# A change to a kernel

A Trainium2 kernel in raw Bass. Each change is traced through the code before it is run; then its result is given, and at the end why.

## The inputs

From the reference program:

~~~python
kernel_name = 'mk_gnn_resnorm_d1_gnn_r32_89f8e5'
_drawn_inputs = setup_inputs
def setup_inputs(seed: int=0):
    np.random.seed(seed)
    _w = jnp.asarray
    def _rec_inputs():
        import jax
        import jax.numpy as jnp
        _gk = jax.random.key(seed)
        x = -0.0002117 + 1 * jax.random.normal(jax.random.fold_in(_gk, 1), (10000, 512), jnp.float32)
        src = jax.random.randint(jax.random.fold_in(_gk, 2), (10000,), 0, 10000, jnp.int32)
        dst = jnp.minimum((10000 * jax.random.uniform(jax.random.fold_in(_gk, 3), (10000,)) ** 2.0).astype(jnp.int32), 9999)
        _o = jnp.argsort(dst, stable=True)
        src = src[_o]
        dst = dst[_o]
        return (x, src, dst)
    x, src, dst = _rec_inputs()
    def _L0_gnn_setup():
        import jax, jax.numpy as jnp
        import numpy as np
        from functools import partial
        N_NODES = 50000
        N_EDGES = 5000
        D = 512
        N_LAYERS = 8
        LN_EPS = 1e-05
        def _layer_norm(x, g, b):
            mu = jnp.mean(x, axis=-1, keepdims=True)
            var = jnp.mean(jnp.square(x - mu), axis=-1, keepdims=True)
            return (x - mu) * jax.lax.rsqrt(var + LN_EPS) * g + b
        key = jax.random.key(seed)
        ks = jax.random.split(key, 4)
        features = jax.random.normal(ks[0], (N_NODES, D), dtype=jnp.float32)
        src = jax.random.randint(ks[1], (N_EDGES,), 0, N_NODES, dtype=jnp.int64)
        dst = jax.random.randint(ks[2], (N_EDGES,), 0, N_NODES, dtype=jnp.int64)
        Ws = jax.random.normal(ks[3], (N_LAYERS, D, D), dtype=jnp.float32) * (1.0 / np.sqrt(D))
        bs = jnp.zeros((N_LAYERS, D), dtype=jnp.float32)
        ln_g = jnp.ones((N_LAYERS, D), dtype=jnp.float32)
        ln_b = jnp.zeros((N_LAYERS, D), dtype=jnp.float32)
        return {'features': features, 'src': src, 'dst': dst, 'Ws': Ws, 'bs': bs, 'ln_g': ln_g, 'ln_b': ln_b}
    _L0_gnn_all = _L0_gnn_setup()
    _L0_gnn_in = {k: v for k, v in _L0_gnn_all.items() if k in ('Ws', 'bs', 'ln_g', 'ln_b')}
    del _L0_gnn_all
    return {'x': x, 'src': src, 'dst': dst, 'L0_gnn_Ws': _L0_gnn_in['Ws'], 'L0_gnn_bs': _L0_gnn_in['bs'], 'L0_gnn_ln_g': _L0_gnn_in['ln_g'], 'L0_gnn_ln_b': _L0_gnn_in['ln_b']}
def setup_inputs(seed=0):
    import zlib
    import numpy as np
    out = dict(_drawn_inputs(seed))
    spreads = {'L0_gnn_bs': (0.0, 0.1), 'L0_gnn_ln_g': (1.0, 0.2), 'L0_gnn_ln_b': (0.0, 0.1)}
    factors = {}
    for name, (base, spread) in spreads.items():
        noise = np.random.default_rng([zlib.crc32(name.encode()), seed]).standard_normal(out[name].shape)
        drawn = base * np.exp(spread * noise) if base else spread * noise
        out[name] = jnp.asarray(drawn.astype(out[name].dtype))
    for name, factor in factors.items():
        out[name] = (out[name] * factor).astype(out[name].dtype)
    return out
~~~

## The kernel

This version passes the check below. Parts that the changes do not touch are left out, as marked.

~~~python
import concourse.bass as bass
from concourse import mybir
from contextlib import ExitStack
N = 10000
E = 10000
D = 512
LAYERS = 8
EPS = 1e-5
P = 128
KB = D // P
ET = P - 1
NE = 80
NR = 80
PADDED = NR * P
GS = 5
SC = 8
RUN = 32
RUNS = 3
CR = RUN * P
UN = 2 * GS
# ... lines 21 to 28 left out
ROWS = PADDED + 1024
NT = NE + UN
TRIO = 3
# ... lines 32 to 44 left out
LC = LAYERS - 1
FAC_STEPS = 8
KINDS = 5
# ... lines 48 to 62 left out
def build(nc, x, src, dst, dst_prev, dst_row, Ws, bs, ln_g, ln_b, out):
    hbufs = [nc.dram_tensor(f"h_rows{i}", (ROWS, D), f32).ap() for i in range(2)]
    rank_d = nc.dram_tensor("node_rows", (P, NR), i32).ap()
    coef_d = nc.dram_tensor("row_factors", (KINDS, LC, SLACK + RUNS * CR), f32).ap()
    vec_d = nc.dram_tensor("row_vectors", (LAYERS, 2 * KINDS, D), f32).ap()
    abc_d = nc.dram_tensor("variance_terms", (LC, 3), f32).ap()
    outs_d = nc.dram_tensor("out_degrees", (PADDED, COLS), f32).ap()
    ctx = ExitStack()
    with ctx:
        def sb(n, s, d=f32):
            return ctx.enter_context(nc.sbuf_tensor(n, s, d))
        def sem(n):
            return ctx.enter_context(nc.semaphore(n))
        agg_t = sb("agg_t", [P, KB, PADDED])
        with nc.sbuf_tensor("dst_low_digits", [P, (NE - HT) // G, P, G], bf16) as kept_digits:
            dst_lo_a = kept_digits
        w_all = sb("w_all", [P, 2, KB, D], f32r)
        w_hi, w_lo = w_all[:, 0, :, :], w_all[:, 1, :, :]
        w_raw = sb("w_raw", [P, 2, D])
        b_rows = sb("b_rows", [P, D], f32r)
        b_raw = w_raw
        with nc.sbuf_tensor("rows", [P, UN, D], f32) as gathered:
# ... lines 85 to 94 stand in the diff
        co_fac_t = sb("constant_factors", [P, TRIO, P], f32r)
        iota = sb("iota", [P, P])
        ones_w = sb("ones_w", [P, P], f32r)
        negm = sb("negm", [2, 1])
        idx = sb("idx", [P, 2, NT + UN], i32)
        idx_now, idx_h = idx[:, 0, :], idx[:, 1, :]
        idx_f = idx[:, 0, 0:NR]
        by_tile = sb("by_tile", [P, 2, NT + AHEAD])
        wgt, rel = by_tile[:, 0, :], by_tile[:, 1, :]
        q0 = sb("q0", [1, NT], i32)
        lay_t = sb("lay_t", [1, LAYERS], i32)
        at_t = sb("at_t", [1, 6], i32)
        slot = sb("slot", [P, UN + 2], i32)
        quads_t = slot[0:1, UN:UN + 2]
        small = sb("small", [P, 25])
        stats = small[:, 0:12].rearrange("p (a b) -> p a b", b=6)
        mv = small[:, 12:16].rearrange("p (a b) -> p a b", b=2)
        var, rstd, mhalf, zcol = small[:, 16:18], small[:, 18:20], small[:, 20:21], small[:, 21:25]
        ps_g = ctx.enter_context(nc.psum_tensor("ps_a", [P, GS, KB, P], f32))
        ps_a = [ps_g[:, i, :, :] for i in range(GS)]
        ps_y = [ctx.enter_context(nc.psum_tensor(f"ps_y{i}", [P, D], f32)) for i in range(2)]
        ps_z = ctx.enter_context(nc.psum_tensor("ps_z", [P, D], f32))
        ps_l = [ps_g[:, 2 * i:2 * i + 2, :, :].rearrange("p a k n -> p (a k n)") for i in range(2)]
# ... lines 118 to 124 stand in the diff
        def view(flat, shape, d):
            if d is not f32:
                flat = flat.bitcast(d)
            if len(shape) == 3:
                flat = flat.rearrange("p (a b) -> p a b", b=shape[2])
            if len(shape) == 4:
                flat = flat.rearrange("p (a b c) -> p a b c", b=shape[2], c=shape[3])
            if len(shape) == 5:
                flat = flat.rearrange("p (a b c d) -> p a b c d", b=shape[2], c=shape[3], d=shape[4])
            return flat
        def words(shape, d):
            size = 1
            for n in shape[1:]:
                size *= n
            return size * (2 if d is bf16 else 4) // 4
        def part(shape, d=f32):
            n = words(shape, d)
            flat = agg_t[:, :, :].rearrange("p k n -> p (k n)")[0:shape[0], Space.at:Space.at + n]
            Space.at += n
            return view(flat, shape, d)
        def lent(home, at, shape, d=f32):
            return view(home[0:shape[0], at:at + words(shape, d)], shape, d)
        w_raw_f = w_raw[:, :, :].rearrange("p a n -> p (a n)")
        rows_f = rows[:, :, :].rearrange("p a n -> p (a n)")
# ... lines 149 to 153 left out
        ramp = lent(w_raw_f, 0, [P, P, G], bf16)
        zero_row = part([P, D])
# ... lines 156 to 165 left out
        ones_r = lent(rows_f, 0, [P, NC * P])
        outs, ins = part([NR, P]), part([NR, P])
        outs_c = lent(rows_f, NC * P, [NR, P, COLS])
        w_ring = [rows[:, 6 + n, :] for n in range(4)]
# ... lines 170 to 173 left out
        only, mixed, plain = part([NR, P]), part([NR, P]), part([NR, P])
# ... lines 175 to 178 left out
        before = part([NR, NC])
# ... lines 180 to 184 left out
        dtab = lent(rows_f, NC * P + P * COLS, [P, NE, COLS])
# ... lines 186 to 191 left out
        is_new, into, order = part([P, NE]), part([P, NE]), part([P, NE])
        cut = part([P, 2])
# ... lines 194 to 199 left out
        p_b, p_g, p_z = [part([LC, D]) for _ in range(3)]
        Space.at = spot
        Space.at = spot - 2 * words([P, 2, CE], bf16)
        v_hi = part([LC, 3, D], f32r)
        Space.at = spot
        v_lo = lent(rows_f, NC * P, [LC, 3, D], f32r)
        c_cols = part([P, KB, LC * 9])
        b_stats, b_mv, b_var, b_rstd = part([LC, 6]), part([LC, 2]), part([LC, 1]), part([LC, 1])
        u_stats, u_mv = part([LC, 3, 6]), part([LC, 3, 2])
        abc = part([LC, 3])
# ... lines 210 to 217 left out
        over = Space.at
# ... lines 219 to 221 left out
        after, Space.at = Space.at, spot
        src_hi_t = part([NR, NE * P], bf16)
        src_lo_t = part([P, NE * P], bf16)
        spot = Space.at = max(after, Space.at)
        dst_hi_t = part([NR, NE * P], bf16)
        dst_lo_t = part([P, NE * P], bf16)
        after, Space.at = Space.at, spot
        put_hi, put_lo = part([P, 2 * CT // G, NR, G], bf16), part([P, 2 * CT // G, P, G], bf16)
        put_v = part([P, 2 * CT // G, 7, NR, G], bf16)
        assert Space.at <= after
        assert after <= KB * PADDED, after
        Space.at = spot
        sum_p, sum_n = part([P, 2, P, G], bf16), part([P, 2, RUNS * RUN, G], bf16)
        sum_v = part([P, 2, 3, RUNS * RUN, G], bf16)
        assert Space.at <= after
        Space.at = over
        cls, scans = part([NR, NC, P]), part([NR, NC, P])
# ... lines 239 to 245 stand in the diff
        col_sum, col_scan, pos = [part([P, NC, NE]) for _ in range(3)]
        l_v, l_g, l_p = part([LC, 3, D]), part([LC, D]), part([LC, D])
        l_u, l_b = l_v[:, 0, :], l_v[:, 1, :]
        assert Space.at <= over + words([P, NE, NR + P], bf16), (Space.at, over)
        def dst_low(pack):
            return (dst_lo_a, pack) if pack < (NE - HT) // G else (dst_lo_z, pack - (NE - HT) // G)
        GX = 4
        Space.at = (GX - 1) * PADDED + (NR // GX - 1) * D
        f_stats, f_mean = part([P, FS, 6]), part([P, 2 * FS, 2])
        f_var, f_rstd, f_shift = part([P, 2 * FS]), part([P, 2 * FS]), part([P, 2 * FS])
        assert GX == KB and Space.at <= KB * PADDED
        def final_rows(t, n):
            at = t // GX * D
            return agg_t[0:n, t % GX, at:at + D]
        prm_in = sem("parameters_in")
        bst_ok = sem("bias_stats_made")
        z_ok = sem("constant_rows_normalised")
# ... lines 263 to 276 left out
        q_step = sem("pool_count_steps")
        ends_ok = sem("edge_ends_made")
        lay_ok = sem("layer_counts_made")
        q0_ok = sem("first_columns_made")
        rank_ok = sem("node_rows_made")
        rank_st = sem("node_rows_stored")
        rank_in = sem("node_rows_in")
        w0_in = sem("first_weights_in")
        ss_hot = sem("sum_one_hots_made")
        ss_sel = sem("sum_weights_made")
        ss_mm = sem("sums_added")
        ss_done = sem("constant_sums_made")
        vari_ok = sem("row_variances_made")
        sqrt_ok = sem("row_roots_made")
        fac_ok = sem("row_factors_made")
        fac_step = sem("row_factor_steps")
        fh_ok = sem("row_factors_high_made")
        fl_ok = sem("row_factors_low_made")
        vh_ok = sem("row_vectors_high_made")
        vl_ok = sem("row_vectors_low_made")
        fac_st = sem("row_factors_stored")
        fill_st = sem("row_factors_filled")
        co_in = sem("constant_factors_in")
        co_pe = sem("constant_products_done")
        co_h = sem("constant_gelu_done")
        co_st = [sem(f"constant_rows_stored{k}") for k in range(TRIO)]
        co_tick = sem("constant_ticks")
        hot_ok = sem("one_hots_made")
        hist_ok = sem("histograms_done")
        turn_ok = sem("one_hots_turned")
        turned = sem("turned_one_hots_kept")
        val_ok = sem("lookup_values_ready")
        lk_ok = sem("lookup_rows_out")
        lk_ev = sem("lookup_rows_copied")
        mk_ok = sem("lookup_rows_masked")
        rd_ok = sem("lookup_rows_summed")
        fl_ev = sem("lookup_sums_kept")
        sc_in = sem("flagged_one_hots_made")
        sc_ok = sem("flagged_chunk_added")
        sums_ok = sem("row_sums_made")
        pre_ok = sem("prefix_done")
# ... lines 318 to 334 left out
        h_clear = sem("h_cleared")
        prev_in = sem("dst_prev_in")
        tick = sem("pool_ticks")
        g_in = [sem(f"rows_gathered{k}") for k in range(UN)]
# ... lines 339 to 383 left out
        def layer_counts(eng, L, earlier=None):
            word = eng.value_load(lay_t[0:1, L:L + 1], min_val=0, max_val=(1 << 21) - 1)
            pairs = within(word & 255, 0, NR // 2 - PAIRS_MIN) + PAIRS_MIN
            its = within((word >> 8) & 255, 0, NE // UN - ITS_MIN) + ITS_MIN
            trios = within(word >> 16, 0, N // (TRIO * P) + 1 - TRIOS_MIN) + TRIOS_MIN if L > 0 else 0
# ... lines 389 to 391 left out
        def place(eng, n, most):
            return eng.value_load(at_t[0:1, n:n + 1], min_val=SLACK if n in (2, 3) else 0, max_val=most)
        def tile_at(first, group, size):
            return within(first + group * size, 0, NT - size)
        def column(eng, t, first_row):
            row = eng.value_load(q0[0:1, bass.ds(t, 1)], min_val=SLACK, max_val=ROWS)
            return within(row - first_row, 0, PADDED - P)
        def trio_row(rb, g):
            return within(rb - (g + 1) * (TRIO * P), 0, SLACK + PADDED - TRIO * P)
        def both(factors):
            return factors.bitcast(f32r).unsqueeze(0).to_broadcast([2, KINDS, TRIO * P])
# ... lines 403 to 412 left out
        def _(sp):
# ... lines 414 to 417 left out
            for tile, table in ((p_b, bs), (p_g, ln_g), (p_z, ln_b)):
                sp.dma_start(tile, table[0:LC, :]).then_inc(prm_in, 16)
# ... lines 420 to 423 left out
            for n in range(2):
                sp.dma_start(coef_d[n * 3:n * 3 + 2, :, 0:SLACK].rearrange("a l (b n) -> (a l) b n", b=2),
                             b_rows[32:32 + 2 * LC, 0:SLACK // 2].bitcast(f32).unsqueeze(1).to_broadcast([2 * LC, 2, SLACK // 2]))\
                  .then_inc(fill_st, 16)
            sp.dma_start(coef_d[2, :, :].rearrange("l (p n) -> p l n", n=P),
                         ones_w[0:(SLACK + RUNS * CR) // P, :].bitcast(f32).unsqueeze(1).to_broadcast([(SLACK + RUNS * CR) // P, LC, P]))\
              .then_inc(fill_st, 16)
            def clear(h):
                sp.dma_start(h.rearrange("(a p) n -> p a n", p=P),
                             zero_row.unsqueeze(1).to_broadcast([P, ROWS // P, D])).then_inc(h_clear, 16)
# ... lines 434 to 439 left out
            for n in range(4, KB * LC):
# ... lines 441 to 444 left out
            sp.wait_ge(u_mm, KB * LC)
# ... lines 446 to 449 left out
            for n in (0, 3):
                kinds = min(3, KINDS - n)
                sp.dma_start(vec_d[1:LAYERS, n:n + kinds, :], v_hi[:, 0:kinds, :].bitcast(f32)).then_inc(vec_st, 16)
            sp.wait_ge(vl_ok, 1)
            for n in (0, 3):
                kinds = min(3, KINDS - n)
                sp.dma_start(vec_d[1:LAYERS, KINDS + n:KINDS + n + kinds, :], v_lo[:, 0:kinds, :].bitcast(f32)).then_inc(vec_st, 16)
            sp.wait_ge(us_ok, 2)
            sp.dma_start(abc_d, abc).then_inc(ab_st, 16)
            sp.wait_ge(ab_st, 16)
            sp.dma_start(abc_b, abc_d.partition_broadcast(P)).then_inc(ab_in, 16)
            sp.wait_ge(lay_ok, 1)
            chunks = place(sp, 5, RUNS)
            sp.sem_inc(fac_st, 16)
            with sp.Fori(0, chunks) as c:
                for n, made_ok, halves in ((0, fh_ok, fac_hi), (3, fl_ok, fac_lo)):
                    sp.wait_ge(made_ok, c * 2 + 2)
                    sp.sem_inc(sp_tick, 1)
                    sp.dma_start(coef_d[n:n + 2, :, bass.ds(c * CR + SLACK, CR)].rearrange("k l (p n) -> p (k l) n", n=RUN),
                                 halves.bitcast(f32).rearrange("p k l n -> p (k l) n")).then_inc(fac_st, 16)
            sp.wait_ge(fac_st, chunks * 32 + 16)
            sp.sem_inc(sp_tick, 1)
            sp.wait_ge(fill_st, 48)
            sp.wait_ge(vec_st, 64)
            sp.wait_ge(h_clear, 32)
            sp.wait_ge(lay_ok, 1)
            sp.wait_ge(q0_ok, 1)
            rb = place(sp, 3, ROWS)
            qb = place(sp, 2, ROWS)
            def weights(L, q):
                sp.wait_ge(w_ok, done(L * KB + q - 1))
                if q == 0:
                    sp.wait_ge(b_ok, done(L))
                sp.dma_start(w_raw[:, q % 2, :], Ws[L, q * P:(q + 1) * P, :]).then_inc(raw_in[q % 2], 16)
            counts = layer_counts(sp, 0)
            for L in range(LAYERS):
                pairs, its, _, pb, ib, _ = counts
                base = pb * 2
                first_row = rb if L > 0 else qb
                if L > 0:
                    for q in range(2, KB):
                        weights(L, q)
                    sp.wait_ge(w_ok, done(L * KB + KB - 1))
                    sp.dma_start(b_raw[0:2, 0, :], bs[L, :].partition_broadcast(2)).then_inc(b_in, 16)
                sp.wait_ge(agg_ok, done(ib * UN + its * UN))
                sp.sem_inc(sp_tick, 1)
                sp.dma_start(gam, ln_g[L, :].partition_broadcast(P)).then_inc(gb_in, 16)
                sp.dma_start(bet, ln_b[L, :].partition_broadcast(P)).then_inc(gb_in, 16)
                if L + 1 < LAYERS:
                    counts = layer_counts(sp, L + 1, counts)
                if L + 1 < LAYERS:
                    for q in range(2):
                        weights(L + 1, q)
                    with sp.Fori(0, pairs) as pair:
                        c = pair * 2
                        for k in range(2):
# ... lines 506 to 508 left out
                            sp.dma_start(hbufs[L % 2][bass.ds(within(first_row + (c + k) * P, 0, ROWS - P), P), :], made[k])\
# ... lines 510 to 513 left out
            def load(q):
                sp.dma_start(agg_t[:, :, bass.ds(q * D, D)],
                             x[bass.ds(q * D, D), :].rearrange("(k p) n -> p k n", p=P)).then_inc(x_in, 16)
# ... lines 517 to 526 left out
            at = (QUADS - 1) * D
            for k in range(FULL % GX):
                sp.dma_start(agg_t[:, k, at:at + D], x[at + k * P:at + k * P + P, :]).then_inc(x_in, 16)
# ... lines 530 to 535 left out
        def _(pool):
# ... lines 537 to 563 left out
            def link(ins):
                steps[0] += 1
                ins.then_inc(q_step, 1)
                pool.wait_ge(q_step, steps[0])
# ... lines 568 to 570 left out
            link(g.tensor_tensor(b_rstd, b_var, mhalf[0:LC, :], ALU.pow))
# ... lines 572 to 605 left out
            scaled(at_f[:, 4:5], at_f[:, 1:2], (SC - 1) / 2, SC)
# ... lines 607 to 626 left out
            for n, size, extra in ((0, 2 * P, 1), (1, UN * ET, 0), (2, TRIO * P, 0)):
# ... lines 628 to 642 left out
            link(g.tensor_scalar(quad_f[:, 0:1], quad_f[:, 0:1], float(QUADS - 2), None, ALU.min))
            link(g.tensor_copy(quads_t, quad_f))
            g.engine_nop().then_inc(lay_ok, 1)
            pool.wait_ge(w0_in, 16 * KB)
            for n in range(KB):
                pool.wait_ge(wh_ok, n + 1)
                g.tensor_tensor(w_lo[:, n, :], w_ring[n], w_hi[:, n, :].bitcast(f32), ALU.subtract).then_inc(w_ok, 1)
            pool.wait_ge(vh_ok, 1)
            pool.wait_ge(deg_ok, 1)
            g.tensor_tensor(v_lo, l_v, v_hi.bitcast(f32), ALU.subtract).then_inc(vl_ok, 1)
            pool.wait_ge(vec_st, 64)
            pool.wait_ge(w_ok, done(KB))
            def turn(L, table, ib, group, landed=None):
                i = ib * UN + group * UN
                for k in range(UN):
                    if k % GS == 0:
                        pool.wait_ge(ix_ok, ib * 2 + group * 2 + (L * 2 + k // GS + 1))
# ... lines 660 to 667 stand in the diff
                     .then_inc(g_in[k], 16)
            def load_factors(L, n):
                own = coef_d[:, L - 1, bass.ds(trio_row(rb, n), TRIO * P)]
                g.dma_start(co_fac.rearrange("r a n -> r (a n)"), both(own)).then_inc(co_in, 16)
            def sum_stage(L, table, its, ib, pb, constants):
                landed = None
                if L > 0:
                    with pool.Fori(1, constants[0]) as n:
                        pool.wait_ge(co_pe, (constants[1] + n) * TRIO)
                        pool.sem_inc(tick, 1)
                        load_factors(L, n)
                    stored(pb * 2)
                    landed = constants[0] + constants[1]
                with pool.Fori(0, its) as group:
                    turn(L, table, ib, group, landed)
            def low(j, c, k):
                pool.wait_ge(hi_ok, done(j + 1))
                pool.sem_inc(tick, 1)
                g.tensor_tensor(s_lo[:, k, :, :], agg_t[:, :, bass.ds(c * P, P)], s_hi[:, k, :, :].bitcast(f32),
                                ALU.subtract).then_inc(lo_ok, 1)
            def inverse(j, k):
                pool.wait_ge(mv_ok, done(j + 1))
                pool.sem_inc(tick, 1)
# ... lines 691 to 699 left out
                    for k in range(2):
                        low(base + c + k + 2, c + k + 2, k)
                        inverse(base + c + k, k)
                inverse(base + nb - 2, 0)
                inverse(base + nb - 1, 1)
            def stored(n):
                for k in range(2):
                    pool.wait_ge(h_st[k], 16 + n * 8)
                    pool.sem_inc(tick, 1)
            counts, rb = layer_counts(pool, 0), place(pool, 3, ROWS)
            for L in range(LAYERS):
                pairs, its, trios, pb, ib, cb = counts
                sum_stage(L, hbufs[(L - 1) % 2] if L > 0 else x, its, ib, pb, (trios, cb))
                if L + 1 < LAYERS:
                    counts = layer_counts(pool, L + 1, counts)
                if L + 1 < LAYERS:
                    pool.wait_ge(agg_ok, done(ib * UN + its * UN))
                    pool.sem_inc(tick, 1)
                    pool.wait_ge(sel_ok, ib * UN + its * UN + (L + 1) * AHEAD)
                    pool.sem_inc(tick, 1)
                    g.dma_start(co_vec, vec_d[L + 1, :, :].bitcast(f32r)).then_inc(co_in, 16)
                    load_factors(L + 1, 0)
                w_stage(pairs, pb)
            g.engine_nop().then_inc(lo_ok, 2)
            stored(pb * 2 + pairs * 2)
            pool.wait_ge(rank_in, 16)
            def gather(t, n):
                if t >= FS:
                    pool.wait_ge(f_sum, t - FS + 1)
                g.indirect_dma_start(out=rows[0:n, t % FS, :], out_offset=None, in_=hbufs[(LAYERS - 1) % 2][:, :],
                                     in_offset=bass.IndirectOffsetOnAxis(ap=idx_f[0:n, t:t + 1], axis=0))\
                 .then_inc(hf_in[t % FS], 16)
            for t, n in TILES[0:FS]:
                gather(t, n)
            for q, (first, last) in enumerate(GROUPS):
                for t, n in TILES[first + FS:last + FS]:
                    gather(t, n)
                own = places(q)
                pool.wait_ge(f_ve, q + 1)
                g.tensor_tensor(f_rstd[:, own], f_var[:, own], mhalf[:, :].to_broadcast([P, own.stop - own.start]),
                                ALU.pow).then_inc(f_rs, 1)
        @block.vector
        def _(dve):
# ... lines 743 to 746 left out
            def link(ins):
                steps[0] += 1
                ins.then_inc(v_step, 1)
                dve.wait_ge(v_step, steps[0])
# ... lines 751 to 1029 left out
                link(v.tensor_copy(pieces[:, 2 + n, :], look[:, KEPT[LEVELS + 2 + n], :]))
            for c in range(CH):
                k = c % 2
                if c >= 2:
                    dve.wait_ge(put_ok, c - 1)
                own = slice(c * CT, c * CT + CT)
                packs = slice(k * CT // G, (k + 1) * CT // G)
                for hot, n, digits in ((put_lo, 1, P), (put_hi, 0, NR)):
                    form = [P, CT // G, digits, G]
                    v.tensor_tensor(hot[:, packs, :, :], ramp[:, 0:digits, :].unsqueeze(1).to_broadcast(form),
                                    packed(spot_b[:, n, own]).unsqueeze(2).to_broadcast(form), ALU.is_equal)\
                     .then_inc(v_step, 1)
                steps[0] += 2
                dve.wait_ge(v_step, steps[0])
                for h in range(CT // G):
                    form = [P, 7, NR, G]
                    mine = slice(c * CT + h * G, c * CT + h * G + G)
                    v.tensor_tensor(put_v[:, packs.start + h, :, :, :],
# ... lines 1048 to 1053 stand in the diff
            v.tensor_copy(new_b, new_i).then_inc(news_ok, 1)
            link(v.tensor_copy(got_w.rearrange(flat), ps_f[1][:, 0:3 * NE]))
            link(v.tensor_copy(pieces[:, 4:7, :], got_w))
            link(v.tensor_scalar(got_i[:, 1, :], got_i[:, 1, :], 1, None, ALU.logical_shift_right))
            dve.wait_ge(rank_st, 16)
            for index, n in ((idx_now, 0), (idx_h, 2)):
                link(v.scalar_tensor_tensor(index[:, 0:NE], got_i[:, n, :], float(P), got_i[:, n + 1, :],
                                            ALU.mult, ALU.add))
            def select(i, k):
                return v.tensor_scalar(sel[:, k % GS, :], iota[:, :], rel[:, bass.ds(i, 1)], wgt[:, bass.ds(i, 1)],
                                       ALU.is_equal, ALU.mult)
# ... lines 1065 to 1074 stand in the diff
            link(v.tensor_tensor(wgt[:, 0:NE], got_w[:, 0, :], got_w[:, 2, :], ALU.add))
            dve.wait_ge(rel_ok, 1)
            link(v.tensor_copy(rel[:, 0:NE], ps_f[2][:, 0:NE]))
            link(v.tensor_copy(sum_q[:, 0:NE], ps_f[3][:, 0:NE]))
            link(v.tensor_tensor_scan(scan_q, ones[:, 0:NT], sum_q, 0.0, ALU.mult, ALU.add))
            link(v.tensor_tensor(scan_q, scan_q, sum_q, ALU.subtract))
            link(v.tensor_scalar(past_q, iota[:, 0:NT], cut[:, 0:1], float(SLACK), ALU.is_ge, ALU.add))
            link(v.tensor_tensor(q0[:, :], scan_q[0:1, :], past_q[0:1, :], ALU.add))
            v.tensor_copy(at_t[0:1, 2:3], q0[0:1, bass.ds(first_tile, 1)]).then_inc(q0_ok, 1)
            dve.wait_ge(q0_ok, 1)
            qb = place(dve, 2, ROWS)
            link(v.scalar_tensor_tensor(target, past_q[:, 0:NE], float(-SLACK), scan_q[:, 0:NE], ALU.add, ALU.add))
            link(v.tensor_tensor(got_i[:, 0, :], target, rel[:, 0:NE], ALU.add))
            link(v.tensor_scalar(got_i[:, 1, :], got_i[:, 0, :], 5, P - 1, ALU.logical_shift_right, ALU.bitwise_and))
            link(v.tensor_copy(spot_b[:, 0, :], got_i[:, 1, :]))
# ... lines 1090 to 1096 stand in the diff
                    dve.wait_ge(ss_mm, done(group * 2 + (h - 1)))
                    dve.sem_inc(dve_tick, 1)
                    for hot, n, digits in ((sum_p, 0, P), (sum_n, 1, RUNS * RUN)):
                        form = [P, digits, G]
                        v.tensor_tensor(hot[:, h, :, :], ramp[:, 0:digits, :],
                                        spot_b[:, n, own].unsqueeze(1).to_broadcast(form), ALU.is_equal).then_inc(ss_hot, 1)
                    dve.wait_ge(ss_hot, group * 4 + (h * 2 + 2))
                    form = [P, 3, RUNS * RUN, G]
                    v.tensor_tensor(sum_v[:, h, :, :, :], sum_n[:, h, :, :].unsqueeze(1).to_broadcast(form),
                                    pieces[:, 4:7, own].unsqueeze(2).to_broadcast(form), ALU.mult).then_inc(ss_sel, 1)
            dve.wait_ge(ss_done, 1)
            cols = RUNS * RUN
            link(v.tensor_copy(row_s, ps_f[0][:, 0:cols]))
            for n in range(1, 3):
# ... lines 1111 to 1117 stand in the diff
                made_steps = [0]
                def step(ins):
                    made_steps[0] += 1
                    ins.then_inc(fac_step, 1)
                    dve.wait_ge(fac_step, c * FAC_STEPS + made_steps[0])
                each = row_s[:, bass.ds(c * RUN, RUN)].unsqueeze(1).to_broadcast(form)
                dve.wait_ge(fac_st, c * 32 + 16)
                dve.sem_inc(dve_tick, 1)
                step(v.tensor_tensor(vari, each, term(0), ALU.mult))
                step(v.tensor_tensor(vari, vari, term(1), ALU.add))
                step(v.tensor_tensor(vari, vari, each, ALU.mult))
                step(v.tensor_tensor(vari, vari, term(2), ALU.add))
                v.tensor_scalar(vari, vari, EPS, None, ALU.max).then_inc(vari_ok, 1)
                dve.wait_ge(sqrt_ok, c + 1)
                step(v.reciprocal(root, root))
                step(v.tensor_tensor(work, root, root, ALU.mult))
                step(v.tensor_tensor(work, work, vari, ALU.mult))
# ... lines 1135 to 1139 left out
                for n, factor in ((1, root), (0, vari)):
                    dve.wait_ge(fh_ok, c * 2 + (2 - n))
                    dve.sem_inc(dve_tick, 1)
                    v.tensor_tensor(fac_lo[:, n, :, :], factor, fac_hi[:, n, :, :].bitcast(f32), ALU.subtract).then_inc(fl_ok, 1)
                assert made_steps[0] == FAC_STEPS
            def first_tiles(L):
                for half in range(2):
                    if L > 0:
                        indices(L, first_mixed + half * GS, half)
                tile = first_mixed if L > 0 else first_tile
                for k in range(AHEAD - 1):
                    select(tile + k, k).then_inc(sel_ok, 1)
            def zero_tail(at):
                v.tensor_copy(agg_t[:, :, bass.ds(at * P, 2 * P)],
                              zcol[:, :].unsqueeze(2).to_broadcast([P, KB, 2 * P])).then_inc(v_tail, 1)
            def sum_stage(L, its, pb, ib, nb, constants):
# ... lines 1156 to 1159 left out
                v.memset(agg_t[:, :, 0:1], 0.0).then_inc(zero_ok, 1)
                if L == 0:
# ... lines 1162 to 1164 left out
                    v.tensor_copy(agg_t[:, :, bass.ds(within(rb - qb, 0, PADDED - 1), 1)], zcol[:, :].unsqueeze(2)).then_inc(zero_ok, 1)
                tile, first_row = (first_mixed, rb) if L > 0 else (first_tile, qb)
                def tiles():
                    with dve.Fori(0, its) as group:
                        t = tile_at(tile, group, UN)
                        i = ib * UN + group * UN
                        for k in range(UN):
# ... lines 1172 to 1176 left out
                            col = agg_t[:, :, bass.ds(r0, 1)]
                            v.tensor_tensor(col, ps_a[k % GS][:, :, 0:1], col, ALU.add).then_inc(edge_ok, 1)
                            if k % GS == GS - 1:
                                indices(L, t + k // GS * GS + UN, k // GS)
# ... lines 1181 to 1197 left out
                if L > 0:
# ... lines 1199 to 1202 left out
                    dve.wait_ge(co_pe, (cb + trios) * TRIO)
                    dve.sem_inc(dve_tick, 1)
                select(tile + AHEAD - 1, AHEAD - 1).then_inc(sel_ok, 1)
                if L > 0:
                    dve.wait_ge(co_h, done((cb + trios) * TRIO))
                    dve.sem_inc(dve_tick, 1)
                tiles()
                if L + 1 < LAYERS:
                    dve.wait_ge(ix_ok, ib * 2 + its * 2 + (L * 2 + 2))
                    dve.wait_ge(sel_ok, ib * UN + its * UN + (L + 1) * AHEAD)
                    dve.sem_inc(dve_tick, 1)
                    first_tiles(L + 1)
            def centre(j, k):
# ... lines 1216 to 1223 left out
                v.scalar_tensor_tensor(ps_t[k], ps_y[k][:, :], mv[:, k, 0:1], gam,
                                       ALU.subtract, ALU.mult).then_inc(t_ok, 1)
            def scale(j, k):
                dve.wait_ge(t_ok, done(j + 1))
                dve.sem_inc(dve_tick, 1)
                dve.wait_ge(rs_ok, done(j + 1))
                v.scalar_tensor_tensor(ps_t[k], ps_t[k], rstd[:, k:k + 1], bet,
                                       ALU.mult, ALU.add).then_inc(u_ok, 1)
            def w_stage(L, pairs, pb):
                base, nb = pb * 2, pairs * 2
                dve.wait_ge(gb_in, (L + 1) * 32)
                dve.sem_inc(dve_tick, 1)
                centre(base, 0)
                with dve.Fori(0, pairs - 1) as pair:
                    j = base + pair * 2
                    for k in range(2):
                        centre(j + k + 1, 1 - k)
                        scale(j + k, k)
                scale(base + nb - 2, 0)
                centre(base + nb - 1, 1)
# ... lines 1244 to 1252 stand in the diff
                if L + 1 < LAYERS:
                    counts = layer_counts(dve, L + 1, counts)
                w_stage(L, pairs, pb)
            def add(t, n):
                dve.wait_ge(hf_in[t % FS], 16 * (t // FS + 1))
                own = final_rows(t, n)
                v.tensor_tensor(own, own, rows[0:n, t % FS, :], ALU.add).then_inc(f_sum, 1)
            def spread(t, n):
                dve.wait_ge(f_sum, t + 1)
                v.bn_stats(f_stats[0:n, t % FS, :], final_rows(t, n)).then_inc(f_st, 1)
            def mean(t, n):
                dve.wait_ge(f_st, t + 1)
                v.bn_aggr(f_mean[0:n, t % (2 * FS), :], f_stats[0:n, t % FS, :]).then_inc(f_mv, 1)
            def shift(q):
                own = places(q)
                dve.wait_ge(f_rs, q + 1)
                v.scalar_tensor_tensor(f_shift[:, own], f_mean[:, own, 0], -1.0, f_rstd[:, own],
# ... lines 1270 to 1285 left out
        def _(act):
# ... lines 1287 to 1289 left out
            for k in range(TRIO):
                act.sem_inc(co_st[k], 16)
# ... lines 1292 to 1306 left out
            def turn(m):
# ... lines 1308 to 1310 left out
                a.activation(table[:, m // 2 * D:m // 2 * D + D], ps_z[0:rows_n, :], ACT.Copy).then_inc(sturned, 1)
# ... lines 1312 to 1315 left out
            a.activation(c_cols.rearrange("p k (l n) -> p k l n", n=9)[:, :, :, 0],
                         ps_z[:, 0:KB * LC].rearrange("p (k l) -> p k l", l=LC), ACT.Copy).then_inc(cz_ok, 1)
            for q in range((LEVELS + 1) * CH, LOOKUPS * CH):
                if q == (LEVELS + 2) * CH:
                    act.wait_ge(u_mm, KB * LC)
                    act.wait_ge(lb_in, 48)
                    a.activation(l_u, ps_z[0:LC, :], ACT.Copy).then_inc(u_ev, 1)
# ... lines 1323 to 1334 left out
            act.wait_ge(lay_ok, 1)
            act.wait_ge(q0_ok, 1)
            chunks = place(act, 5, RUNS)
            with act.Fori(0, chunks) as c:
                act.wait_ge(vari_ok, c + 1)
                act.sem_inc(act_tick, 1)
                act.wait_ge(fac_st, c * 32 + 16)
                act.sem_inc(act_tick, 1)
                a.activation(root, vari, ACT.Sqrt).then_inc(sqrt_ok, 1)
                for n, factor in ((1, root), (0, vari)):
                    act.wait_ge(fac_ok, c * 2 + (2 - n))
                    act.sem_inc(act_tick, 1)
                    a.activation(fac_hi[:, n, :, :], factor, ACT.Copy).then_inc(fh_ok, 1)
# ... lines 1348 to 1351 left out
            first_tile, first_mixed = place(act, 0, NE), place(act, 1, NE)
            qb, rb = place(act, 2, ROWS), place(act, 3, ROWS)
            def constant_trio(L, n, g):
                row = trio_row(rb, g)
                def store(k):
                    hold(co_h, done(n * TRIO + k + 1))
                    act.dma_start(hbufs[L % 2][bass.ds(row + k * P, P), :], co_out[:, k, :]).then_inc(co_st[k], 16)
                for k in range(TRIO):
                    hold(co_pe, n * TRIO + k + 1)
                    hold(co_st[k], n * 16 + 16)
                    a.activation(co_out[:, k, :], ps_co[k], ACT.Gelu).then_inc(co_h, 1)
                    if k > 0:
                        store(k - 1)
                store(TRIO - 1)
# ... lines 1366 to 1368 left out
            def sum_stage(L, its, pb, ib):
# ... lines 1370 to 1372 left out
                tile, first_row = (first_mixed, rb) if L > 0 else (first_tile, qb)
                with act.Fori(0, its) as group:
                    t = tile_at(tile, group, UN)
                    for k in range(UN):
                        i = ib * UN + group * UN
# ... lines 1378 to 1380 left out
                        a.activation(agg_t[:, :, bass.ds(r0 + 1, P - 1)], ps_a[k % GS][:, :, 1:P], ACT.Copy)\
                         .then_inc(ev_ok, 1)
            def high(j, c, k):
                hold(y_ok, done(j - 1))
                a.activation(s_hi[:, k, :, :], agg_t[:, :, bass.ds(c * P, P)], ACT.Copy).then_inc(hi_ok, 1)
# ... lines 1386 to 1392 left out
            def w_stage(L, pairs, its, pb, ib):
# ... lines 1394 to 1396 left out
                hold(ev_ok, done(ib * UN + its * UN))
                hold(edge_ok, done(ib * UN + its * UN))
                for n in range(3):
                    high(base + n, n, n % 2)
                with act.Fori(0, pairs - 2) as pair:
                    c = pair * 2
                    for k in range(2):
                        j = base + c
                        high(j + k + 3, c + k + 3, 1 - k)
                        gelu(j + k, j, k, L + 1 == LAYERS, bass.ds(within(rb + (c + k) * P, 0, ROWS - P), P))
                high(base + nb - 1, nb - 1, 1)
                for n in range(4, 0, -1):
                    gelu(base + nb - n, base + nb - n - n % 2, n % 2, L + 1 == LAYERS,
                         bass.ds(within(rb + (nb - n) * P, 0, ROWS - P), P))
# ... lines 1411 to 1435 left out
        def _(pe):
# ... lines 1437 to 1475 left out
            def look_up(q):
# ... lines 1477 to 1489 left out
                for h in range(2):
                    m = mm(ps_l[q % 2][:, h * D:h * D + D], values,
                           high[:, c * CE + h * D:c * CE + h * D + D], start=True, stop=True)
# ... lines 1493 to 1509 left out
            def turn_constants():
                pe.wait_ge(c_ok, 1)
                pe.wait_ge(sturned, 4 * CH)
                for k in range(KB):
                    m = nc.tensor.transpose(ps_z[:, k * LC:k * LC + LC], p_b[:, k * P:k * P + P],
                                            ident_f[0:LC, 0:LC])
                m.then_inc(ct_ok, 1)
            def multiply(n):
# ... lines 1518 to 1521 left out
                mm(ps_z[0:LC, :], c_cols[:, n % KB, at:at + LC], w_ring[n % 4], start=n == 0,
                   stop=n == KB * LC - 1).then_inc(u_mm, 1)
# ... lines 1524 to 1566 left out
                pe.wait_ge(keep_ok, 1)
                pe.wait_ge(rank_ok, 1)
                pe.wait_ge(u_ev, 1)
                places(0)
            for lev in range(LEVELS):
                lookup(lev)
            lookup(REAL, turn_constants)
            lookup(LEVELS + 1)
            lookup(LEVELS + 2, first_places)
            lookup(LEVELS + 3)
            for c in range(CH):
                k = c % 2
                for j in range(CT):
                    t, pack = c * CT + j, (k * CT + j) // G
                    if j % G == 0:
                        pe.wait_ge(put_in, t // G + 1)
                    mm(ps_f[0][:, 0:4 * NE].rearrange("p (a b) -> p a b", b=NE), put_lo[:, pack, :, j % G],
                       put_v[:, pack, 0:4, :, j % G], start=t == 0, stop=t == NE - 1)
# ... lines 1585 to 1595 stand in the diff
            mm(sums, ident_b, nothing, start=True, stop=False)
            with pe.Fori(0, groups) as group:
                for h in range(2):
                    pe.wait_ge(ss_sel, group * 2 + (h + 1))
                    pe.sem_inc(pe_tick, 1)
                    for j in range(G):
                        m = mm(sums.rearrange("p (a b) -> p a b", a=3), sum_p[:, h, :, j], sum_v[:, h, :, :, j],
                               start=False, stop=False)
                    m.then_inc(ss_mm, 1)
            mm(sums, ident_b, nothing, start=False, stop=True).then_inc(ss_done, 1)
            def constant_stage(L, pb, trios, cb):
                pe.wait_ge(t_ok, done(pb * 2))
                pe.sem_inc(pe_tick, 1)
                with pe.Fori(0, trios) as g:
                    pe.wait_ge(co_in, (cb + g) * 16 + (L + 1) * 16)
                    pe.sem_inc(pe_tick, 1)
                    for k in range(TRIO):
                        pe.wait_ge(co_h, done((cb + g) * TRIO - TRIO + k + 1))
                        pe.sem_inc(pe_tick, 1)
                        mm(ps_co[k], co_fac[:, k, :], co_vec, start=True, stop=True).then_inc(co_pe, 1)
            def sum_stage(L, its, ib):
                with pe.Fori(0, its) as group:
                    for k in range(UN):
                        i = ib * UN + group * UN
# ... lines 1620 to 1623 left out
                        for b in range(KB):
                            m = mm(ps_a[k % GS][:, b, :], rows[:, k, b * P:(b + 1) * P], sel[:, k % GS, :],
                                   start=True, stop=True)
                        m.then_inc(agg_ok, 1)
            def bridge(L, pb):
# ... lines 1629 to 1632 left out
                for _ in range(BRIDGE):
# ... lines 1634 to 1667 left out
def kernel(x, src, dst, L0_gnn_Ws, L0_gnn_bs, L0_gnn_ln_g, L0_gnn_ln_b):
# ... lines 1669 to 1685 left out
    args.append(nc.dram_tensor("out_0", (N, D), f32, kind="ExternalOutput").ap())
    build(nc, *args)
    return run(nc, [arrays], core_ids=[0]).results[0]["out_0"]
~~~

## The check

Each version is built for the chip and then run in the instruction-level simulator with its race detector on. The run must end, and the outputs must be finite and agree with the reference within bounds. A version can fail by a data race, a semaphore race, a deadlock, NaN or inf, wrong values, a read of memory that it has not written, or a refusal by the build. The simulator fills memory that was never written with NaN and refuses most reads of bytes that still belong to an earlier tile.

## Change 1, to the kernel above

~~~diff
--- before.py
+++ after.py
@@ -85,10 +85,11 @@
             rows = gathered
         s_hi = sb("s_hi", [P, 2, KB, P], f32r)
         s_lo = sb("s_lo", [P, 2, KB, P], f32r)
-        sb("rows_rest", [P, UN - 5, D])
+        sb("rows_made", [P, 2, D])
         co_vec_t = sb("constant_vectors", [P, D], f32r)
+        sb("rows_rest", [P, UN - 7, D])
         made = [rows[:, 4, :], rows[:, 5, :]]
-        gam, bet = rows[:, 6, :], rows[:, 7, :]
+        gam, bet = rows[:, 8, :], rows[:, 9, :]
         with nc.sbuf_tensor("sel", [P, GS, P], f32) as selections:
             sel = selections
         sb("sel_first", [P, GS - TRIO, P])
@@ -118,7 +119,7 @@
         ps_f = [ps_g[:, i, :, :].rearrange("p k n -> p (k n)") for i in range(GS)]
         ps_r = [ps_f[4][:, 0:CT], ps_y[0][:, 0:CT]]
         ps_co = [ps_y[0][:, :], ps_y[1][:, :], ps_f[3]]
-        co_out, co_vec, co_fac = rows[:, 6:9, :], co_vec_t[0:2 * KINDS, :], co_fac_t[0:2 * KINDS, :, :]
+        co_out, co_vec, co_fac = rows[:, 7:10, :], co_vec_t[0:2 * KINDS, :], co_fac_t[0:2 * KINDS, :, :]
         ps_t = [ps_z[:, :], ps_f[4]]
         class Space:
             at = 0
@@ -239,7 +240,7 @@
         spot, Space.at = Space.at, over
         row_s, abc_b = part([P, RUNS * RUN]), part([P, LC, 3])
         vari, root, work = [part([P, LC, RUN]) for _ in range(3)]
-        fac_hi, fac_lo = [part([P, 2, LC, RUN], f32r) for _ in range(2)]
+        fac_hi, fac_lo = [lent(w_raw_f, n * 2 * LC * RUN, [P, 2, LC, RUN], f32r) for n in range(2)]
         assert Space.at <= spot
         Space.at = spot
         keep = part([P, NC, NE], bf16)
@@ -660,8 +661,11 @@
                         pool.sem_inc(tick, 1)
                         pool.wait_ge(agg_ok, done(i + k - GS))
                         pool.sem_inc(tick, 1)
-                    if 6 <= k < 6 + TRIO and L > 0:
-                        pool.wait_ge(co_st[k - 6], landed * 16 + 16)
+                    if k == 6 and L > 0:
+                        pool.wait_ge(co_pe, landed * TRIO)
+                        pool.sem_inc(tick, 1)
+                    if k > 6 and L > 0:
+                        pool.wait_ge(co_st[k - 7], landed * 16 + 16)
                         pool.sem_inc(tick, 1)
                     g.indirect_dma_start(out=rows[:, k, :], out_offset=None, in_=table[:, :],
                                          in_offset=bass.IndirectOffsetOnAxis(ap=slot[:, k:k + 1], axis=0))\
@@ -1048,6 +1052,9 @@
                                     put_hi[:, packs.start + h, :, :].unsqueeze(1).to_broadcast(form),
                                     pieces[:, :, mine].unsqueeze(2).to_broadcast(form), ALU.mult)\
                      .then_inc(put_in, 1)
+            dve.wait_ge(lay_ok, 1)
+            first_tile, first_mixed, rb = place(dve, 0, NE), place(dve, 1, NE), place(dve, 3, ROWS)
+            groups, chunks = place(dve, 4, NE // SC), place(dve, 5, RUNS)
             dve.wait_ge(put_ok, CH)
             link(v.tensor_copy(got_i.rearrange(flat), ps_f[0][:, 0:4 * NE]))
             link(v.tensor_scalar(new_i, got_i[:, 1, :], 1, None, ALU.bitwise_and))
@@ -1065,10 +1072,6 @@
             def indices(L, t, half):
                 table = idx_h if L > 0 else idx_now
                 v.tensor_copy(slot[:, half * GS:half * GS + GS], table[:, bass.ds(t, GS)]).then_inc(ix_ok, 1)
-            dve.wait_ge(lay_ok, 1)
-            first_tile = place(dve, 0, NE)
-            first_mixed = place(dve, 1, NE)
-            rb = place(dve, 3, ROWS)
             for half in range(2):
                 indices(0, first_tile + half * GS, half)
             link(v.tensor_tensor(got_w[:, 0, :], got_w[:, 0, :], got_w[:, 1, :], ALU.add))
@@ -1090,7 +1093,6 @@
             link(v.tensor_scalar(got_i[:, 2, :], got_i[:, 0, :], 12, 5, ALU.logical_shift_right, ALU.logical_shift_left))
             link(v.tensor_scalar(got_i[:, 0, :], got_i[:, 0, :], RUN - 1, None, ALU.bitwise_and))
             link(v.tensor_tensor(spot_b[:, 1, :], got_i[:, 0, :], got_i[:, 2, :], ALU.add))
-            groups = place(dve, 4, NE // SC)
             with dve.Fori(0, groups) as group:
                 for h in range(2):
                     own = bass.ds(group * SC + h * G, G)
@@ -1111,7 +1113,6 @@
                 link(v.tensor_tensor(row_s, row_s, ps_f[0][:, n * cols:n * cols + cols], ALU.add))
             dve.wait_ge(ab_in, 16)
             form = [P, LC, RUN]
-            chunks = place(dve, 5, RUNS)
             def term(n):
                 return abc_b[:, :, n:n + 1].to_broadcast(form)
             with dve.Fori(0, chunks) as c:
@@ -1244,9 +1245,9 @@
                 scale(base + nb - 1, 1)
             first_tiles(0)
             counts = layer_counts(dve, 0)
-            dve.wait_ge(fac_st, chunks * 32 + 16)
+            dve.wait_ge(fl_ok, chunks * 2)
             dve.sem_inc(dve_tick, 1)
-            link(v.memset(agg_t[:, :, 1:4 * P], 0.0))
+            dve.wait_ge(h_clear, 32)
             for L in range(LAYERS):
                 pairs, its, trios, pb, ib, cb = counts
                 sum_stage(L, its, pb, ib, pairs * 2, (trios, cb))
@@ -1585,11 +1586,11 @@
                     m = mm(ps_f[1][:, 0:3 * NE].rearrange("p (a b) -> p a b", b=NE), put_lo[:, pack, :, j % G],
                            put_v[:, pack, 4:7, :, j % G], start=t == 0, stop=t == NE - 1)
                 m.then_inc(put_ok, 1)
+            pe.wait_ge(lay_ok, 1)
+            groups = place(pe, 4, NE // SC)
             pe.wait_ge(news_ok, 1)
             mm(ps_f[2][:, 0:NE], upto_b, new_b, start=True, stop=True)
             mm(ps_f[3][:, 0:NE], ones_b, new_b, start=True, stop=True).then_inc(rel_ok, 1)
-            pe.wait_ge(lay_ok, 1)
-            groups = place(pe, 4, NE // SC)
             sums = ps_f[0][:, 0:3 * RUNS * RUN]
             nothing = zero_row.bitcast(bf16)[:, 0:3 * RUNS * RUN]
             pe.wait_ge(ss_sel, 1)
~~~

### Trace

1. Hunks, in order.
- SBUF names over `rows`: `rows_made`, `co_vec_t`, then `rows_rest`; `gam, bet` go to slots 8, 9.
- `co_out` goes from `rows[:, 6:9, :]` to `rows[:, 7:10, :]`.
- `fac_hi, fac_lo` leave `agg_t` for `w_raw_f`.
- Pool's `turn`: slot 6 waits on `co_pe`; slots 7 to 9 wait on `co_st`.
- DVE: the `lay_ok` wait and five `place` loads move before `put_ok`.
- DVE before the layer loop: the `fac_st` wait and the memset of `agg_t[:, :, 1:4 * P]` go; waits on `fl_ok` and `h_clear` come.
- PE: `lay_ok` and `groups` move before `news_ok`.

2. Does the new layout still line up with the slots? `UN` is 10 and a slot is 512 words. `s_hi` and `s_lo` take 2*4*128 = 1024 words each, slots 0-1 and 2-3. `rows_made` takes 4-5, `co_vec_t` 6 and `rows_rest` (UN-7 = 3) 7-9. The total stays at ten slots, so `made` = 4, 5, `co_vec` = 6, `gam` = 8, `bet` = 9 and `co_out` = 7, 8, 9 match the names.

3. Can a gather overwrite `co_vec` in slot 6? Its readers are the products that increment `co_pe`, three per trio. With cb = 0 and 5 trios, `landed` is 5 and pool waits for 15, which is every product up to this layer. Later trips find it already met. The next increments need pool's own later `co_in`, so nothing can fill the count early. In the other direction, the `co_vec` load waits for all of the layer's `agg_ok`. Closed.

4. Can a gather overwrite `co_out`? k = 7, 8, 9 wait for `co_st[0..2]` at `landed*16+16`, the initial 16 plus 16 per store. Each slot meets its own store's semaphore. Closed.

5. Can `co_out` overwrite live `gam` or `bet`? `co_out[:, 1, :]` is `gam` and `co_out[:, 2, :]` is `bet`. The constant GELUs come on ACT after the previous layer's GELUs, whose inputs come out of `scale`, the reader of `bet`; `centre` reads `gam` before that. The next `gam` and `bet` loads wait for every `agg_ok`, hence for gathers that came after the `co_st` waits. Closed as far as the printed lines go.

6. Do the factor buffers fit in `w_raw`? Each has 2*7*32 = 448 words: 0-447 and 448-895, of 1024. `ramp` takes 128*4/2 = 256 words at 0. Its last printed readers are the `sum_p`/`sum_n` compares, waited for through `ss_hot` before `ss_sel`, and `ss_done` comes before `vari_ok`, for which ACT waits before writing `fac_hi`. The next printed writer of `w_raw` is SP's layer 1 weight load, after `sp.wait_ge(fac_st, chunks * 32 + 16)` on the same sequencer. The layer 0 bias load and any other tenant of `w_raw` are left out.

7. Can the earlier `lay_ok` waits deadlock? The DVE work now behind the wait produces `news_ok` and its own links. Printed pool code before `lay_ok` uses none of these; part of it is left out. PE's `news_ok` matmuls also move behind it. `at_t` entries 0, 1, 3, 4 and 5 are complete at `lay_ok`, and entry 2 is still loaded after `q0_ok`. No cycle shows.

8. Does a column go unwritten without the memset? A tile's ACT copy writes r0+1 to r0+127. At most 127 new rows move the next r0 to r0+127, which is covered. `past_q` adds one more at the cut, giving at most r0+128, and the column `rb - qb` is zeroed explicitly. Column 0 has its own memset. The tail code is partly left out, but `zero_tail` exists. No NaN follows from the printed lines.

9. Is `zero_row` free when `agg_t` is written? The two clears give 32 on `h_clear`, and DVE now waits for that before its `zero_ok` memset. `v_hi` lies in `agg_t` too, and pool waits `vec_st` 64 before any gather that leads to ACT's copies.

10. What else did the removed `fac_st` wait order? `fac_st` counts SP's stores of factors into `coef_d`. For chunks = 2 the full value is 80. The replacement, `dve.wait_ge(fl_ok, chunks * 2)`, is 4, met by DVE's own subtractions; it says nothing about the DMA. The Trainium skill's page "DMA: Bandwidth & Descriptors" says that a DMA reading what an earlier one wrote needs a wait on its completion semaphore, and that queues give no such order.

11. The reader of `coef_d` is pool's `load_factors(L + 1, 0)`. At L = 0 it follows waits on `agg_ok` for its*UN and `sel_ok` for its*UN + AHEAD. Before the change DVE waited for `fac_st` 80 and then issued `select(tile + AHEAD - 1, AHEAD - 1).then_inc(sel_ok, 1)`, so pool's `sel_ok` wait carried the order. Now that select follows `fl_ok` and `h_clear` in place of that wait.

12. Does another path carry it? In-loop waits `c * 32 + 16` on DVE and ACT reach 48 for c = 1, which is chunk 0's stores; the last chunk's pair is never covered. SP waits for 80, but in layer 0 it then waits for `agg_ok` and loads `gam` and `bet`; DVE sees `gb_in` only in `w_stage`, after the selects pool waits on. Pool after `lay_ok` waits for `w0_in`, `wh_ok`, `w_ok`, `vh_ok`, `deg_ok` and `vec_st`, not `fac_st`. ACT's lines 1348-1351 and parts of the PE stages are left out and could hold a wait.

13. Do the bytes overlap? `trio_row(rb, 0)` is `rb - 384`, the top of the constant rows, and kinds 0, 1, 3 and 4 come from the chunk stores. With `chunks` sized to reach these rows, the first trio read falls in the last chunk, whose completion is the unordered one.

14. Weighing: slots, sizes, `co_pe` and the moved loads hold. The forecast is a data race in DRAM on `coef_d`, between SP's last factor stores and pool's first factor load for layer 1. It rests on the removed `fac_st` wait having been the only link, and the left-out ACT and PE lines leave doubt.

Verdict before the run: it fails with a data race (chance of passing: 40 in 100).

### Result

The version failed with a data race.

~~~text
RaceCondition: Single-core race (core 0)
READ(row_factors) without proper synchronization with prior op WRITE(row_factors) that updates row_factors_stored to 32, but this READ only waited on row_factors_stored >= 16. Both are SDMA packets (numbered per (queue, engine) ring, over the whole run, in the order their producers registered them): prior is packets on HWDGE queue of SP (qSPDynamicHW) engines 0,1,2,3,4,5,6,7,8,9,10,11,12,13,14,15 (#54 on engine 0); current is packets on SWDGE queue 0 (qPoolDynamic) engines 0,1 (#111 on engine 0): different DMA queues, and nothing but a waited semaphore orders packets across queues. Remedy: wai [cut]
Prior Instruction I-168 :  SP DMACopy out=[dt.float32@row_factors_set:R[SP_tmp_166][[32, 128], [13056, 14], [1, 32]], R64[SP_bcreg1_lo:SP_bcreg1_hi]] in=[dt.float32@w_raw_set:[[1024, 128], [32, 14], [1, 32]], R64[SP_bcreg1_lo:SP_bcreg1_hi]] queue=qSPDynamicHW mode=Copy oob_is_err=True cce_op=AluOpType.bypass single_packet=False ant_dge_precooked=True  update:S[row_factors_stored]+=16
Current Instruction I-1887 :  PL DMACopy out=[dt.float32r@constant_factors_set:[[384, 10], [1, 1], [1, 384]], R64[Pool_bcreg0_lo:Pool_bcreg0_hi]] in=[dt.float32r@row_factors_set:R[Pool_tmp_1885][[0, 2], [91392, 5], [1, 384]], R64[Pool_bcreg0_lo:Pool_bcreg0_hi]] queue=qPoolDynamic mode=Copy oob_is_err=True cce_op=AluOpType.bypass single_packet=False ant_dge_precooked=False  update:S[constant_factors_in]+=16
~~~

## Trying a fix

Steps 10 to 13 found this fault. I-168, SP's store from `w_raw`, raises `row_factors_stored` to 32; I-1887 is `load_factors(1, 0)` on Pool, covered only for 16. Pool itself must wait for the full `chunks * 32 + 16` there, which leaves DVE's early start intact. The remedy is cut.

~~~diff
--- before.py
+++ after.py
@@ -722,4 +722,8 @@
                     pool.wait_ge(sel_ok, ib * UN + its * UN + (L + 1) * AHEAD)
                     pool.sem_inc(tick, 1)
+                    if L == 0:
+                        chunks = place(pool, 5, RUNS)
+                        pool.wait_ge(fac_st, chunks * 32 + 16)
+                        pool.sem_inc(tick, 1)
                     g.dma_start(co_vec, vec_d[L + 1, :, :].bitcast(f32r)).then_inc(co_in, 16)
                     load_factors(L + 1, 0)
~~~

The full count covers both stores of every chunk, and all later factor loads follow this wait on Pool. SP issues the stores before its layer loop and needs nothing from Pool's layer 1, so no cycle appears. Entry 5 of `at_t` is complete at `lay_ok`. The risk is a second fault that this race hid: something else the removed DVE wait ordered, a tenant of `w_raw` in left-out lines, or a column that the removed memset had filled. Chance of passing: 77 in 100.

The patched version passed the check.

The run confirms that the direct wait closes the race and that no second fault was hiding behind it in the simulator; the patched version was not run on a chip. It cures the fault and keeps DVE free of the full wait. The wait need not stand on Pool itself, as the try says: a full wait on another engine, passed to Pool by a later increment, would also order the read, as DVE's did before the change. It orders slightly more than needed: the `co_vec` load, which reads only `vec_d`, now also waits for the factor stores. No other printed place needs mending.

## Why change 1 failed

The Trainium skill's page "DMA: Bandwidth & Descriptors" requires the first DMA's completion semaphore before a dependent DMA is issued, since no queue orders a DMA's read after an earlier DMA's write. Before change 1, DVE's full `fac_st` wait supplied that, and the `sel_ok` increment passed it to pool. `fl_ok` counts subtractions, not stores. A chip could read stale factors, though layer 0's work makes that unlikely in time; not run.

The trace in hindsight. The forecast was right. Steps 10 to 12 decided it. The figures for `chunks = 2` (80, 48 and 4) are correct as an example. The message's 16 points to one chunk, since a trip with c = 1 would have made DVE wait for 48 before its selects; for one chunk the full count is 48 and `fl_ok` reaches 2, and step 13's last chunk is then the only one. The result settles the doubt in steps 12 and 14: the left-out ACT and PE lines carry no sufficient `fac_st` wait to this read. Steps 5, 6, 7 and 8 rested partly on left-out lines; the patched version keeps those parts and passed.

To carry over. When a completion wait on one engine is replaced by a wait on the compute that feeds the DMA, list every later access to the DMA's bytes, on any engine, that the old wait ordered, directly or through a later increment, and check that each still has an order. Test the case where the loop runs once, when its in-loop waits cover no store.
